# A change to a kernel

A Trainium2 kernel in raw Bass. Each change is traced through the code before it is run; then its result is given, and at the end why.

## The inputs

From the reference program:

~~~python
kernel_name = 'mk_prb_d1_jaxref_r8_01c802'
~~~

The reference program's inputs, by name, type and shape:

~~~text
L0_attn_x: float32 [32, 256, 128]
L0_attn_wq: float32 [128, 1024]
L0_attn_wk: float32 [128, 256]
L0_attn_wv: float32 [128, 256]
L0_attn_wr: float32 [128, 64]
L0_attn_wo: float32 [1024, 128]
L0_ffn_Win: float32 [128, 64]
L0_ffn_bin_: float32 [64]
L0_ffn_W1: float32 [64, 16]
L0_ffn_b1: float32 [64, 16]
L0_ffn_W2: float32 [64, 16]
L0_ffn_b2: float32 [64]
L0_ffn_Wout: float32 [64, 128]
L0_ffn_bout: float32 [128]
~~~

## The kernel

This version passes the check below.

~~~python
import concourse.bass as bass
from concourse import mybir
from contextlib import ExitStack
import numpy as np
B, N, E = 32, 256, 128
NH, NKV, D, ND = 16, 4, 64, 4
HP = NH // 2
NB = N // 128
F = D // 2
M, INNER = 64, 16
SCALE = float(D) ** -0.5
BIG = 1.0e9
EPS = 1.0e-5
ROUND = 12582912.0
TURN = 6.283185
C_ID, C_TRI, C_BEFORE, C_FREQ, C_COLS = 0, 128, 256, 384, 385
def shape_constants():
    c = np.zeros((128, C_COLS), np.float32)
    row, col = np.arange(128)[:, None], np.arange(128)[None, :]
    c[:, C_ID:C_ID + 128] = row == col
    c[:, C_TRI:C_TRI + 128] = np.where(col > row, -BIG, 0.0)
    c[:, C_BEFORE:C_BEFORE + 128] = row < col
    freq = 1.0 / 10000.0 ** (np.arange(0, D, 2, dtype=np.float64) / D)
    c[:, C_FREQ] = (freq / (2 * np.pi)).astype(np.float32)[np.arange(128) % F]
    return c
def routed_attention_block(nc, x, wq, wk, wv, wr, wo, Win, bin_, W1, b1, W2, b2, Wout, bout, consts, out):
    fp32, bf16 = mybir.dt.float32, mybir.dt.bfloat16
    ALU, ACT, AX = mybir.AluOpType, mybir.ActivationFunctionType, mybir.AxisListType
    ctx = ExitStack()
    with ctx:
        def sb(name, shape, dt=fp32):
            return ctx.enter_context(nc.sbuf_tensor(name, shape, dt))
        def sem(name):
            return ctx.enter_context(nc.semaphore(name))
        cst = sb("cst", [128, C_COLS])
        ident = cst[:, C_ID:C_ID + 128]
        ident_bf = sb("ident_bf", [128, 128], bf16)
        before_bf = sb("before_bf", [128, 128], bf16)
        ones_bf = sb("ones_bf", [128, 128], bf16)
        causal0 = sb("causal0", [128, 2, 128])
        causal1 = sb("causal1", [128, 2, 256])
        quarter = sb("quarter", [128, 1])
        eps = sb("eps", [128, 1])
        wq_sb = sb("wq_sb", [128, NH * D])
        wq_rot = sb("wq_rot", [128, NH * D])
        wk_two = sb("wk_two", [128, NKV, 2, D])
        wk_rot = sb("wk_rot", [128, NKV, 2, D])
        wv_sb = sb("wv_sb", [128, NKV * D])
        wr_sb = sb("wr_sb", [128, NH * ND])
        wo_sb = sb("wo_sb", [128, HP, E])
        win_sb = sb("win_sb", [128, M])
        wout_sb = sb("wout_sb", [128, NB, E])
        bin_sb = sb("bin_sb", [128, 1])
        b2_sb = sb("b2_sb", [128, 1])
        w1_sb = sb("w1_sb", [128, INNER])
        b1_sb = sb("b1_sb", [128, INNER])
        w2_sb = sb("w2_sb", [128, INNER])
        bout_sb = sb("bout_sb", [128, E])
        mean = sb("mean", [128, B * NB])
        rstd = sb("rstd", [128, B * NB])
        va, vb, vc = (sb(n, [128, B * NB]) for n in ("va", "vb", "vc"))
        x_ln = sb("x_ln", [128, 2, NB, E])
        x_res = sb("x_res", [128, 2, NB, E])
        xn = sb("xn", [128, NB, E])
        xnT = sb("xnT", [128, 2, N])
        lg = sb("lg", [128, NB * NH, ND])
        ge0 = sb("ge0", [128, NB * NH, 3])
        ge1 = sb("ge1", [128, NB * NH, 2])
        ge2 = sb("ge2", [128, NB * NH, 1])
        win = sb("win", [128, NB * NH, ND])
        mem = sb("mem", [128, NB * NH, ND])
        mem_bf = sb("mem_bf", [128, NB * NH, ND], bf16)
        low = sb("low", [128, NB * NH, 1])
        slot = sb("slot", [128, 2, NB * NH, ND])
        sel = sb("sel", [128, NB * NH, 2, ND])
        sv = sb("sv", [128, NB * NH, 2])
        se = sb("se", [128, NB * NH, 2])
        smax = sb("smax", [128, NB * NH, 1])
        ssum = sb("ssum", [128, NB * NH, 1])
        wslot = sb("wslot", [128, 2, NB, NH, 2])
        pos_bf = sb("pos_bf", [128, NB * NH, 2], bf16)
        code = sb("code", [64, 2, 2, 2 * N])
        turns = sb("turns", [128, 2, 2 * N])
        whole = sb("whole", [128, 2, 2 * N])
        cs = sb("cs", [128, 2, HP, 2, 2 * N])
        prod = sb("prod", [128, 2, 2, 2 * N])
        rot = sb("rot", [128, 2, 2, 2 * N])
        qk = sb("qk", [128, 2, 2, 2, 2 * N])
        neg_s = sb("neg_s", [128, 2, 3, 512])
        neg_max = sb("neg_max", [128, 2, 4])
        expd = sb("expd", [128, 2, 3, 512])
        total = sb("total", [128, 2, 4])
        recip = sb("recip", [128, 2, 4])
        coef = sb("coef", [128, 2, 4])
        sums = sb("sums", [128, 2, 768])
        probs = sb("probs", [128, 2, 384])
        probsT = sb("probsT", [128, 2, 384])
        v_sb = sb("v_sb", [128, 2, NB, NKV * D])
        yT = sb("yT", [128, HP, N])
        sT = sb("sT", [128, 128])
        hT = sb("hT", [128, 4, 128])
        gT = sb("gT", [128, 2, 128])
        part = sb("part", [128, NB, E])
        res = sb("res", [128, 2, NB, E])
        wk_in = prod[:, 0, 0, 0:NKV * D]
        st = expd[:, 0, 0, 0:B * NB * 6].rearrange("p (t c) -> p t c", c=6)
        def pb(name):
            return ctx.enter_context(nc.psum_tensor(name, [128, 512], fp32))
        p_score = [pb(f"p_score{u}") for u in range(3)]
        p_q, p_k, p_misc, p_pt, p_y = (pb(n) for n in ("p_q", "p_k", "p_misc", "p_pt", "p_y"))
        consts_in, weights_in = sem("consts_in"), sem("weights_in")
        x_all_in, norm_step, std_ready = sem("x_all_in"), sem("norm_step"), sem("std_ready")
        norm_sync, weights_made, consts_made = sem("norm_sync"), sem("weights_made"), sem("consts_made")
        zeroed, stats_read = sem("zeroed"), sem("stats_read")
        x_ln_in = [sem("x_ln_in0"), sem("x_ln_in1")]
        x_res_in = [sem("x_res_in0"), sem("x_res_in1")]
        stored = [sem("stored0"), sem("stored1")]
        xn_made, xnT_mm, xnT_made = sem("xn_made"), sem("xnT_mm"), sem("xnT_made")
        logits_mm, logits_made, sT_made = sem("logits_mm"), sem("logits_made"), sem("sT_made")
        route_step, mem_made, slot_made, slot_exp = sem("route_step"), sem("mem_made"), sem("slot_made"), sem("slot_exp")
        diff_made, wslot_made = sem("diff_made"), sem("wslot_made")
        pos_mm, pos_sel, pos_made = sem("pos_mm"), sem("pos_sel"), sem("pos_made")
        code_mm, code_made = sem("code_mm"), sem("code_made")
        v_mm, v_made = sem("v_mm"), sem("v_made")
        turn_mm, turn_made, whole_made = sem("turn_mm"), sem("turn_made"), sem("whole_made")
        frac_made, abs_made, table_made = sem("frac_made"), sem("abs_made"), sem("table_made")
        q_mm, k_mm, q_prod, k_prod = sem("q_mm"), sem("k_mm"), sem("q_prod"), sem("k_prod")
        rot_made = sem("rot_made")
        qk_in = [sem("qk_in0"), sem("qk_in1")]
        score_mm, score_neg, exp_made, slots_added = sem("score_mm"), sem("score_neg"), sem("exp_made"), sem("slots_added")
        coef_step, probs_made, pt_mm, pt_made = sem("coef_step"), sem("probs_made"), sem("pt_mm"), sem("pt_made")
        y_mm, yT_made = sem("y_mm"), sem("yT_made")
        relu_made, g_step = sem("relu_made"), sem("g_step")
        pe_waited, dve_waited = sem("pe_waited"), sem("dve_waited")
        out_mm, out_read, out_made = sem("out_mm"), sem("out_read"), sem("out_made")
        WEIGHT_LOADS = 7 + 6 * NB
        x_tok = x.rearrange("b (n p) e -> p b n e", p=128)
        out_tok = out.rearrange("b (n p) e -> p b n e", p=128)
        def wait(eng, s, value):
            if not (isinstance(value, int) and value <= 0):
                eng.wait_ge(s, value)
        def first(b):
            return isinstance(b, int) and b == 0
        def loads_of(b, par):
            return b * 8 + (16 - 8 * par)
        def body(eng, steps, prologue):
            prologue()
            steps(0, 0, True)
            with eng.Fori(0, (B - 2) // 2) as i:
                steps(i * 2 + 1, 1, True)
                steps(i * 2 + 2, 0, True)
            steps(B - 1, 1, False)
        def lagged(b, k, lag):
            g = k - lag
            if g < 0:
                return b - 1, g + NH, not first(b)
            return b, g, g < NH
        block = ctx.enter_context(nc.Block())
        @block.sync
        def _(sp):
            def load_ln(nb, par):
                wait(sp, xn_made, nb - 1)
                sp.dma_start(x_ln[:, par], x_tok[:, bass.ds(nb, 1)]).then_inc(x_ln_in[par], 16)
            def place(b, hp, par):
                H, r = b * HP + hp, hp % 2
                wait(sp, rot_made, 2 * H + 2)
                wait(sp, score_mm, 6 * H - 6)
                if hp == 0:
                    sp.wait_ge(code_made, 2 * b + 2)
                for h in range(2):
                    sp.dma_start(qk[64 * h:64 * h + 64, r, :, h, :], rot[64 * h:64 * h + 64, r]).then_inc(qk_in[r], 16)
                    head = 2 * hp + h
                    c0 = 64 - 64 * h
                    sp.dma_start(qk[c0:c0 + ND, r, :, h, :], code[ND * head:ND * head + ND, par]).then_inc(qk_in[r], 16)
            def prologue():
                sp.dma_start(cst[:, :], consts).then_inc(consts_in, 16)
                stage = cs[:, 1].rearrange("p a b c -> p (a b c)").rearrange("p (t n e) -> p t n e", t=B, n=NB)
                for q in range(4):
                    sp.dma_start(stage[:, 8 * q:8 * q + 8], x_tok[:, 8 * q:8 * q + 8]).then_inc(x_all_in, 16)
                sp.dma_start(wq_sb[:, :], wq).then_inc(weights_in, 16)
                sp.dma_start(wk_in, wk).then_inc(weights_in, 16)
                sp.dma_start(wv_sb[:, :], wv).then_inc(weights_in, 16)
                sp.dma_start(wr_sb[:, :], wr).then_inc(weights_in, 16)
                sp.dma_start(wo_sb[:, :, :], wo.rearrange("(h p) e -> p h e", p=128)).then_inc(weights_in, 16)
                sp.dma_start(win_sb[:, :], Win).then_inc(weights_in, 16)
                sp.dma_start(bout_sb[:, :], bout.rearrange("(o e) -> o e", o=1).broadcast_to([128, E])).then_inc(weights_in, 16)
                col = lambda v: v.rearrange("(m o) -> m o", o=1)
                for blk in range(NB):
                    rows = slice(64 * blk, 64 * blk + 64)
                    for dst, src in ((w1_sb, W1), (b1_sb, b1), (w2_sb, W2)):
                        sp.dma_start(dst[rows, :], src).then_inc(weights_in, 16)
                    sp.dma_start(bin_sb[rows, :], col(bin_)).then_inc(weights_in, 16)
                    sp.dma_start(b2_sb[rows, :], col(b2)).then_inc(weights_in, 16)
                load_ln(0, 0)
                sp.dma_start(x_res[:, 0], x_tok[:, 0:1]).then_inc(x_res_in[0], 16)
                sp.wait_ge(zeroed, 2)
                for blk in range(NB):
                    sp.dma_start(wout_sb[64 * blk:64 * blk + 64, blk, :], Wout).then_inc(weights_in, 16)
                place(0, 0, 0)
            def steps(b, par, more):
                for k in range(NH):
                    if k == 0 and more:
                        load_ln(b + 1, 1 - par)
                    if k == 6:
                        if not first(b):
                            sp.wait_ge(out_made, b)
                            sp.dma_start(out_tok[:, bass.ds(b - 1, 1)], res[:, 1 - par]).then_inc(stored[1 - par], 16)
                        if more:
                            if not first(b):
                                sp.wait_ge(stored[1 - par], loads_of(b - 1, 1 - par))
                            sp.dma_start(x_res[:, 1 - par], x_tok[:, bass.ds(b + 1, 1)]).then_inc(x_res_in[1 - par], 16)
                    if k % 2 == 0 and k < NH - 2:
                        place(b, k // 2 + 1, par)
                    if k == NH - 2 and more:
                        place(b + 1, 0, 1 - par)
            body(sp, steps, prologue)
            sp.wait_ge(out_made, B)
            sp.dma_start(out_tok[:, B - 1:B], res[:, (B - 1) % 2]).then_inc(stored[(B - 1) % 2], 16)
            sp.wait_ge(stored[0], 16 * (B // 2))
            sp.wait_ge(stored[1], 16 * (B // 2))
        @block.tensor
        def _(pe):
            mm = nc.tensor.matmul
            def transpose_x(nb, par):
                pe.wait_ge(xn_made, nb + 1)
                wait(pe, turn_made, HP * nb)
                for blk in range(NB):
                    last = nc.tensor.transpose(p_misc[:, 128 * blk:128 * blk + 128], xn[:, blk, :], ident)
                last.then_inc(xnT_mm, 1)
            def logits(nb, par):
                pe.wait_ge(xnT_made, nb + 1)
                for blk in range(NB):
                    mm(p_misc[:, 64 * blk:64 * blk + 64], xnT[:, par, 128 * blk:128 * blk + 128], wr_sb[:, :],
                       start=True, stop=True)
                for blk in range(NB):
                    last = mm(p_misc[64 * blk:64 * blk + 64, 128:256], win_sb[:, :],
                              xnT[:, par, 128 * blk:128 * blk + 128], start=True, stop=True)
                last.then_inc(logits_mm, 1)
            def values(nb, par):
                pe.wait_ge(logits_made, nb + 1)
                pe.wait_ge(sT_made, nb + 1)
                wait(pe, out_read, nb - 1)
                for blk in range(NB):
                    last = mm(p_misc[:, 256 * blk:256 * blk + 256], xnT[:, par, 128 * blk:128 * blk + 128],
                              wv_sb[:, :], start=True, stop=True)
                last.then_inc(v_mm, 1)
            def positions(nb, par):
                pe.wait_ge(mem_made, nb + 1)
                pe.wait_ge(v_made, nb + 1)
                m = mem_bf[:, :, :].rearrange("p (n h) d -> p n (h d)", n=NB)
                mm(p_misc[:, 0:64], before_bf[:, :], m[:, 0], start=True, stop=True)
                mm(p_misc[:, 64:128], ones_bf[:, :], m[:, 0], start=True, stop=False)
                mm(p_misc[:, 64:128], before_bf[:, :], m[:, 1], start=False, stop=True).then_inc(pos_mm, 1)
            def codes(nb, par):
                pe.wait_ge(slot_made, nb + 1)
                pe.wait_ge(pos_sel, nb + 1)
                pe.sem_inc(pe_waited, 1)
                for s in range(2):
                    for blk in range(NB):
                        at = 256 * s + 128 * blk
                        last = nc.tensor.transpose(p_misc[0:64, at:at + 128], slot[:, s, NH * blk:NH * blk + NH, :].rearrange("p h d -> p (h d)"), ident)
                last.then_inc(code_mm, 1)
            def turn(nb, hp):
                if hp == 0:
                    pe.wait_ge(pos_made, nb + 1)
                    pe.wait_ge(code_made, 2 * nb + 2)
                wait(pe, turn_made, HP * nb + hp)
                for s in range(2):
                    for blk in range(NB):
                        at = 256 * s + 128 * blk
                        for h in range(2):
                            one = pos_bf[:, NH * blk + 2 * hp + h, s:s + 1].broadcast_to([128, D])
                            last = mm(p_misc[64 * h:64 * h + 64, at:at + 128], one, ident_bf[:, :], start=True, stop=True)
                last.then_inc(turn_mm, 1)
            def project(b, hp, par):
                H = b * HP + hp
                pe.wait_ge(xnT_made, b + 1)
                wait(pe, q_prod, H)
                mm(p_q[:, 0:256], wq_sb[:, 128 * hp:128 * hp + 128], xnT[:, par], start=True, stop=True)
                mm(p_q[:, 256:512], wq_rot[:, 128 * hp:128 * hp + 128], xnT[:, par], start=True, stop=True).then_inc(q_mm, 1)
                if hp % 2 == 0:
                    wait(pe, k_prod, H)
                    kv = hp // 2
                    mm(p_k[:, 0:256], wk_two[:, kv].rearrange("p a d -> p (a d)"), xnT[:, par], start=True, stop=True)
                    mm(p_k[:, 256:512], wk_rot[:, kv].rearrange("p a d -> p (a d)"), xnT[:, par],
                       start=True, stop=True).then_inc(k_mm, 1)
            def scores(b, g):
                G, h, r = b * NH + g, g % 2, (g // 2) % 2
                H_in_ring = b * (HP // 2) + g // 4
                if h == 0:
                    pe.wait_ge(qk_in[r], 64 * H_in_ring + 64)
                q, key = qk[:, r, 0, h, :], qk[:, r, 1, h, :].rearrange("p (t j) -> p t j", t=2)
                wait(pe, score_neg, 3 * G - 2)
                for s in range(2):
                    last = mm(p_score[0][:, 256 * s:256 * s + 256], q[:, 256 * s:256 * s + 128], key[:, :, 0:128],
                              start=True, stop=True)
                last.then_inc(score_mm, 1)
                for s in range(2):
                    wait(pe, score_neg, 3 * G - 1 + s)
                    mm(p_score[1 + s][:, :], q[:, 256 * s + 128:256 * s + 256], key, start=True, stop=True).then_inc(score_mm, 1)
            def transpose_probs(b, g):
                G = b * NH + g
                pe.wait_ge(probs_made, G + 1)
                wait(pe, pt_made, G)
                for j in range(3):
                    last = nc.tensor.transpose(p_pt[:, 128 * j:128 * j + 128], probs[:, g % 2, 128 * j:128 * j + 128], ident)
                last.then_inc(pt_mm, 1)
            def mix_values(b, g, par):
                G, h, kv = b * NH + g, g % 2, g // (NH // NKV)
                pe.wait_ge(pt_made, G + 1)
                pe.wait_ge(v_made, b + 1)
                if h == 0:
                    wait(pe, yT_made, b * HP + g // 2)
                rows, vs = slice(64 * h, 64 * h + 64), slice(D * kv, D * kv + D)
                mm(p_y[rows, 0:256], v_sb[:, par, 0, vs], probsT[:, g % 2, 0:256], start=True, stop=False)
                mm(p_y[rows, 128:256], v_sb[:, par, 1, vs], probsT[:, g % 2, 256:384], start=False, stop=True).then_inc(y_mm, 1)
            def project_out(b, par, *bank_read):
                for s, value in bank_read:
                    pe.wait_ge(s, value)
                pe.wait_ge(yT_made, HP * b + HP)
                pe.wait_ge(g_step, INNER * (b + 1))
                for blk in range(NB):
                    o = p_misc[:, 128 * blk:128 * blk + 128]
                    for hp in range(HP):
                        mm(o, yT[:, hp, 128 * blk:128 * blk + 128], wo_sb[:, hp, :], start=(hp == 0), stop=False)
                    last = mm(o, gT[:, par, :], wout_sb[:, blk, :], start=False, stop=True)
                last.then_inc(out_mm, 1)
            def prologue():
                pe.wait_ge(consts_in, 16)
                pe.wait_ge(consts_made, 3)
                pe.wait_ge(weights_in, 16 * WEIGHT_LOADS)
                pe.wait_ge(weights_made, 5)
                transpose_x(0, 0)
                logits(0, 0)
                values(0, 0)
                positions(0, 0)
                codes(0, 0)
                for hp in range(HP):
                    turn(0, hp)
                project(0, 0, 0)
                project(0, 1, 0)
            def steps(b, par, more):
                for k in range(NH + (0 if more else 3)):
                    if k < NH:
                        scores(b, k)
                    lb, g, there = lagged(b, k, 2)
                    if there:
                        transpose_probs(lb, g)
                    lb, g, there = lagged(b, k, 3)
                    if there:
                        mix_values(lb, g, par if k >= 3 else 1 - par)
                    if k < NH and k % 2 == 1:
                        hp = (k + 3) // 2
                        if hp < HP:
                            project(b, hp, par)
                        elif more:
                            project(b + 1, hp - HP, 1 - par)
                    if more and k == 0:
                        transpose_x(b + 1, 1 - par)
                    if more and k == 1:
                        logits(b + 1, 1 - par)
                    if k == 3 and not first(b):
                        project_out(b - 1, 1 - par, *(((logits_made, b + 2), (sT_made, b + 2)) if more else ((turn_made, HP * B),)))
                    if more and k == 3:
                        values(b + 1, 1 - par)
                        positions(b + 1, 1 - par)
                    if more and k == 5:
                        codes(b + 1, 1 - par)
                    if more and 6 <= k < 10:
                        turn(b + 1, 2 * (k - 6))
                        turn(b + 1, 2 * (k - 6) + 1)
            body(pe, steps, prologue)
            project_out(B - 1, (B - 1) % 2, (out_read, B - 1))
        @block.scalar
        def _(act):
            fn = nc.scalar.activation
            def keep_xT(nb, par):
                act.wait_ge(xnT_mm, nb + 1)
                wait(act, q_mm, HP * (nb - 1))
                fn(xnT[:, par], p_misc[:, 0:256], ACT.Copy).then_inc(xnT_made, 1)
            def keep_logits(nb):
                act.wait_ge(logits_mm, nb + 1)
                wait(act, wslot_made, nb)
                wait(act, relu_made, INNER * nb)
                fn(lg[:, :, :].rearrange("p a d -> p (a d)"), p_misc[:, 0:128], ACT.Copy).then_inc(logits_made, 1)
                fn(sT[:, :], p_misc[:, 128:256], ACT.Identity, bias=bin_sb[:, 0:1]).then_inc(sT_made, 1)
            def keep_values(nb, par):
                act.wait_ge(v_mm, nb + 1)
                wait(act, y_mm, NH * (nb - 1))
                fn(v_sb[:, par].rearrange("p n d -> p (n d)"), p_misc[:, :], ACT.Copy).then_inc(v_made, 1)
            def slot_exps(nb):
                act.wait_ge(diff_made, nb + 1)
                wait(act, wslot_made, nb)
                fn(se[:, :, :], sv[:, :, :], ACT.Exp).then_inc(slot_exp, 1)
            def keep_codes(nb, par):
                act.wait_ge(code_mm, nb + 1)
                for r in range(2):
                    wait(act, qk_in[r], 64 * (HP // 2) * (nb - 1))
                fn(code[:, par, 0, :], p_misc[0:64, :], ACT.Copy, scale=-1.0, bias=1.0).then_inc(code_made, 1)
                fn(code[:, par, 1, :], p_misc[0:64, :], ACT.Copy, scale=-BIG).then_inc(code_made, 1)
            def keep_turns(nb, hp):
                act.wait_ge(turn_mm, HP * nb + hp + 1)
                wait(act, frac_made, HP * nb + hp - 1)
                fn(turns[:, hp % 2], p_misc[:, :], ACT.Copy, scale=cst[:, C_FREQ:C_FREQ + 1]).then_inc(turn_made, 1)
            def trig(nb, par):
                act.wait_ge(abs_made, HP * (nb + 1))
                act.wait_ge(frac_made, HP * (nb + 1))
                cos, sin = cs[:, par, :, 0, :], cs[:, par, :, 1, :]
                fn(cos, cos, ACT.Sin, bias=quarter[:, 0:1], scale=-TURN).then_inc(table_made, 1)
                fn(sin, sin, ACT.Sin, scale=TURN).then_inc(table_made, 1)
            def relus(nb, js):
                for j in js:
                    act.wait_ge(sT_made, nb + 1)
                    wait(act, g_step, INNER * nb + j - 3)
                    fn(hT[:, j % 4], sT[:, :], ACT.Relu, bias=b1_sb[:, j:j + 1], scale=w1_sb[:, j:j + 1]).then_inc(relu_made, 1)
            def exps(b, g):
                G, r = b * NH + g, g % 2
                act.wait_ge(score_neg, 3 * G + 1)
                wait(act, slots_added, 2 * G - 3)
                wait(act, probs_made, G - 1)
                for s in range(2):
                    last = fn(expd[:, r, 0, 256 * s:256 * s + 256], neg_s[:, r, 0, 256 * s:256 * s + 256], ACT.Exp,
                              bias=neg_max[:, r, s:s + 1], scale=-1.0, accum_out=total[:, r, s:s + 1])
                last.then_inc(exp_made, 1)
                wait(act, slots_added, 2 * G - 2)
                for s in range(2):
                    act.wait_ge(score_neg, 3 * G + 2 + s)
                    fn(expd[:, r, 1 + s, :], neg_s[:, r, 1 + s, :], ACT.Exp, bias=neg_max[:, r, 2 + s:3 + s], scale=-1.0,
                       accum_out=total[:, r, 2 + s:3 + s]).then_inc(exp_made, 1)
            def keep_probsT(b, g):
                G = b * NH + g
                act.wait_ge(pt_mm, G + 1)
                wait(act, y_mm, G - 1)
                fn(probsT[:, g % 2], p_pt[:, 0:384], ACT.Copy).then_inc(pt_made, 1)
            def keep_yT(b, hp):
                act.wait_ge(y_mm, 2 * (b * HP + hp) + 2)
                if hp == 0:
                    wait(act, out_mm, b)
                fn(yT[:, hp], p_y[:, 0:256], ACT.Copy).then_inc(yT_made, 1)
            def prologue():
                act.wait_ge(norm_sync, 1)
                fn(vc[:, :], vb[:, :], ACT.Sqrt, bias=eps[:, 0:1]).then_inc(std_ready, 1)
                keep_xT(0, 0)
                keep_logits(0)
                keep_values(0, 0)
                slot_exps(0)
                keep_codes(0, 0)
                for hp in range(HP):
                    keep_turns(0, hp)
                trig(0, 0)
                relus(0, range(INNER))
            def steps(b, par, more):
                for k in range(NH + (0 if more else 3)):
                    lb, g, there = lagged(b, k, 1)
                    if there:
                        exps(lb, g)
                    lb, g, there = lagged(b, k, 2)
                    if there:
                        keep_probsT(lb, g)
                    lb, g, there = lagged(b, k, 3)
                    if there and g % 2 == 1:
                        keep_yT(lb, g // 2)
                    if not more:
                        continue
                    if k == 0:
                        keep_xT(b + 1, 1 - par)
                    if k == 1:
                        keep_logits(b + 1)
                    if k == 3:
                        keep_values(b + 1, 1 - par)
                        slot_exps(b + 1)
                    if k == 5:
                        keep_codes(b + 1, 1 - par)
                    if 6 <= k < 10:
                        keep_turns(b + 1, 2 * (k - 6))
                        keep_turns(b + 1, 2 * (k - 6) + 1)
                    if k == 10:
                        trig(b + 1, 1 - par)
                    if 11 <= k < 15:
                        relus(b + 1, range(4 * (k - 11), 4 * (k - 11) + 4))
            body(act, steps, prologue)
        @block.vector
        def _(dve):
            tt, ts, stt = nc.vector.tensor_tensor, nc.vector.tensor_scalar, nc.vector.scalar_tensor_tensor
            lgv = lg[:, :, :]
            def norm(nb, par):
                dve.wait_ge(x_ln_in[par], loads_of(nb, par))
                wait(dve, xnT_mm, nb)
                for blk in range(NB):
                    t = nb * NB + blk
                    last = ts(xn[:, blk, :], x_ln[:, par, blk, :], mean[:, bass.ds(t, 1)], rstd[:, bass.ds(t, 1)],
                              ALU.subtract, ALU.mult)
                last.then_inc(xn_made, 1)
            def route(nb, par, part):
                STEPS = 12
                count = [0 if part == 0 else 10]
                def step(ins):
                    count[0] += 1
                    ins.then_inc(route_step, 1)
                    dve.wait_ge(route_step, nb * STEPS + count[0])
                if part == 0:
                    dve.wait_ge(logits_made, nb + 1)
                    wait(dve, pos_mm, nb)
                    wait(dve, code_mm, nb)
                    l = lambda a, b_: lgv[:, :, a:b_]
                    tt(ge0[:, :, :], l(0, 1).broadcast_to([128, NB * NH, 3]), l(1, 4), ALU.is_ge)
                    tt(ge1[:, :, :], l(1, 2).broadcast_to([128, NB * NH, 2]), l(2, 4), ALU.is_ge)
                    step(tt(ge2[:, :, :], l(2, 3), l(3, 4), ALU.is_ge))
                    tt(win[:, :, 0:1], ge0[:, :, 0:1], ge0[:, :, 1:2], ALU.add)
                    tt(win[:, :, 1:2], ge1[:, :, 0:1], ge1[:, :, 1:2], ALU.add)
                    step(tt(win[:, :, 2:4], ge0[:, :, 1:3], ge1[:, :, :], ALU.add))
                    tt(win[:, :, 0:1], win[:, :, 0:1], ge0[:, :, 2:3], ALU.add)
                    tt(win[:, :, 1:2], win[:, :, 1:2], ge0[:, :, 0:1], ALU.subtract)
                    tt(win[:, :, 2:3], win[:, :, 2:3], ge2[:, :, :], ALU.subtract)
                    step(tt(win[:, :, 3:4], win[:, :, 3:4], ge2[:, :, :], ALU.add))
                    for n, (op, bound) in enumerate(((ALU.is_ge, 2.0), (ALU.is_ge, 1.0), (ALU.is_le, 0.0), (ALU.is_le, 1.0))):
                        last = ts(mem[:, :, n:n + 1], win[:, :, n:n + 1], bound, None, op)
                    step(last)
                    nc.vector.tensor_copy(mem_bf[:, :, :], mem[:, :, :]).then_inc(mem_made, 1)
                    nc.vector.tensor_copy(slot[:, 0, :, 0:1], mem[:, :, 0:1])
                    tt(slot[:, 0, :, 1:2], mem[:, :, 1:2], mem[:, :, 0:1], ALU.is_gt)
                    step(tt(low[:, :, :], mem[:, :, 0:1], mem[:, :, 1:2], ALU.add))
                    step(tt(slot[:, 0, :, 2:3], mem[:, :, 2:3], low[:, :, :], ALU.is_gt))
                    step(tt(slot[:, 1], mem[:, :, :], slot[:, 0], ALU.subtract))
                    ins = tt(sel[:, :, 0, :], slot[:, 0], lgv, ALU.mult)
                    ins.then_inc(slot_made, 1)
                    step(tt(sel[:, :, 1, :], slot[:, 1], lgv, ALU.mult))
                    step(nc.vector.tensor_reduce(sv[:, :, :], sel[:, :, :, :], AX.X, ALU.add))
                    step(tt(smax[:, :, :], sv[:, :, 0:1], sv[:, :, 1:2], ALU.max))
                    assert count[0] == 10
                    tt(sv[:, :, :], sv[:, :, :], smax[:, :, :].broadcast_to([128, NB * NH, 2]), ALU.subtract).then_inc(diff_made, 1)
                else:
                    dve.wait_ge(slot_exp, nb + 1)
                    step(tt(ssum[:, :, :], se[:, :, 0:1], se[:, :, 1:2], ALU.add))
                    step(nc.vector.reciprocal(ssum[:, :, :], ssum[:, :, :]))
                    w = wslot[:, par].rearrange("p n h s -> p (n h) s")
                    tt(w, se[:, :, :], ssum[:, :, :].broadcast_to([128, NB * NH, 2]), ALU.mult).then_inc(wslot_made, 1)
                    dve.wait_ge(pos_mm, nb + 1)
                    pos = p_misc[:, 0:128].rearrange("p (a d) -> p a d", d=ND)
                    tt(sel[:, :, 0, :], pos, slot[:, 0], ALU.mult)
                    tt(sel[:, :, 1, :], pos, slot[:, 1], ALU.mult).then_inc(pos_sel, 1)
                    dve.wait_ge(pos_sel, nb + 1)
                    with nc.allow_low_precision(reason="positions are integers below 256, exact in bf16"):
                        nc.vector.tensor_reduce(pos_bf[:, :, :], sel[:, :, :, :], AX.X, ALU.add).then_inc(pos_made, 1)
            def rounds(nb, hp):
                dve.wait_ge(turn_made, HP * nb + hp + 1)
                wait(dve, frac_made, HP * nb + hp - 1)
                ts(whole[:, hp % 2], turns[:, hp % 2], ROUND, -ROUND, ALU.add, ALU.add).then_inc(whole_made, 1)
            def absolutes(nb, par, hp):
                dve.wait_ge(frac_made, HP * nb + hp + 1)
                stt(cs[:, par, hp, 0, :], cs[:, par, hp, 1, :], -1.0, cs[:, par, hp, 1, :], ALU.mult, ALU.max).then_inc(abs_made, 1)
            def rotate(b, hp, par):
                H = b * HP + hp
                dve.wait_ge(table_made, 2 * b + 2)
                table = cs[:, par, hp].rearrange("p c (s i) -> p c s i", s=2)
                for what, (bank, mm_done, n, prod_done) in enumerate(((p_q, q_mm, H + 1, q_prod),
                                                                      (p_k, k_mm, b * (HP // 2) + hp // 2 + 1, k_prod))):
                    dve.wait_ge(mm_done, n)
                    wait(dve, rot_made, 2 * H - 1 + what)
                    for c in range(2):
                        last = tt(prod[:, what, c].rearrange("p (s i) -> p s i", s=2),
                                  bank[:, 256 * c:256 * c + 256].rearrange("p (o i) -> p o i", o=1).broadcast_to([128, 2, N]),
                                  table[:, c], ALU.mult)
                    last.then_inc(prod_done, 1)
            def negate(b, g):
                G, r = b * NH + g, g % 2
                ttr = nc.vector.tensor_tensor_reduce
                dve.wait_ge(score_mm, 3 * G + 1)
                wait(dve, exp_made, 3 * G - 5)
                dve.sem_inc(dve_waited, 1)
                for s in range(2):
                    cols = slice(256 * s, 256 * s + 256)
                    last = ttr(out=neg_s[:, r, 0, cols], in0=p_score[0][:, cols], in1=causal0[:, :, :].rearrange("p t j -> p (t j)"),
                               scale=-SCALE, scalar=3.0e38, op0=ALU.add, op1=ALU.min, accum_out=neg_max[:, r, s:s + 1])
                last.then_inc(score_neg, 1)
                for s in range(2):
                    dve.wait_ge(score_mm, 3 * G + 2 + s)
                    wait(dve, exp_made, 3 * G - 4 + s)
                    dve.sem_inc(dve_waited, 1)
                    ttr(out=neg_s[:, r, 1 + s, :], in0=p_score[1 + s][:, :], in1=causal1[:, :, :].rearrange("p t j -> p (t j)"),
                        scale=-SCALE, scalar=3.0e38, op0=ALU.add, op1=ALU.min,
                        accum_out=neg_max[:, r, 2 + s:3 + s]).then_inc(score_neg, 1)
            def combine(b, g, par):
                G, r = b * NH + g, g % 2
                dve.wait_ge(exp_made, 3 * G + 3)
                nc.vector.reciprocal(recip[:, r], total[:, r]).then_inc(coef_step, 1)
                dve.wait_ge(coef_step, 4 * G + 1)
                tt(coef[:, r].rearrange("p (n s) -> p n s", n=NB), wslot[:, par, :, g, :],
                   recip[:, r].rearrange("p (n s) -> p n s", n=NB), ALU.mult).then_inc(coef_step, 1)
                dve.wait_ge(coef_step, 4 * G + 2)
                dve.wait_ge(slots_added, 2 * G + 2)
                wait(dve, pt_mm, G - 1)
                p0, p1 = probs[:, r, 0:128], probs[:, r, 128:384]
                ts(p0, sums[:, r, 0:128], coef[:, r, 0:1], None, ALU.mult).then_inc(coef_step, 1)
                ts(p1, sums[:, r, 256:512], coef[:, r, 2:3], None, ALU.mult).then_inc(coef_step, 1)
                dve.wait_ge(coef_step, 4 * G + 3)
                stt(p0, sums[:, r, 128:256], coef[:, r, 1:2], p0, ALU.mult, ALU.add)
                dve.wait_ge(coef_step, 4 * G + 4)
                stt(p1, sums[:, r, 512:768], coef[:, r, 3:4], p1, ALU.mult, ALU.add).then_inc(probs_made, 1)
            def gate(nb, par, js):
                for j in js:
                    dve.wait_ge(relu_made, INNER * nb + j + 1)
                    if j == 0:
                        wait(dve, out_mm, nb - 1)
                        ts(gT[:, par], hT[:, 0], w2_sb[:, 0:1], b2_sb[:, 0:1], ALU.mult, ALU.add).then_inc(g_step, 1)
                    else:
                        dve.wait_ge(g_step, INNER * nb + j)
                        stt(gT[:, par], hT[:, j % 4], w2_sb[:, j:j + 1], gT[:, par], ALU.mult, ALU.add).then_inc(g_step, 1)
            def finish(b, par):
                dve.wait_ge(out_mm, b + 1)
                dve.wait_ge(x_res_in[par], loads_of(b, par))
                tt(part[:, :, :], p_misc[:, 0:256].rearrange("p (n e) -> p n e", n=NB), x_res[:, par], ALU.add).then_inc(out_read, 1)
                dve.wait_ge(out_read, b + 1)
                for blk in range(NB):
                    last = tt(res[:, par, blk, :], part[:, blk, :], bout_sb[:, :], ALU.add)
                last.then_inc(out_made, 1)
            def prologue():
                dve.wait_ge(consts_in, 16)
                for dst, src in ((ident_bf, ident), (before_bf, cst[:, C_BEFORE:C_BEFORE + 128])):
                    nc.vector.tensor_copy(dst[:, :], src).then_inc(consts_made, 1)
                nc.vector.memset(ones_bf[:, :], 1.0).then_inc(consts_made, 1)
                nc.vector.memset(quarter[:, :], float(np.pi / 2))
                nc.vector.memset(eps[:, :], EPS)
                nc.vector.memset(causal1[:, :, 0:128], 0.0)
                nc.vector.memset(slot[:, :, :, :], 0.0)
                tri = cst[:, C_TRI:C_TRI + 128]
                for t in range(2):
                    nc.vector.tensor_copy(causal0[:, t], tri)
                    nc.vector.tensor_copy(causal1[:, t, 128:256], tri)
                dve.wait_ge(x_all_in, 64)
                stage = cs[:, 1].rearrange("p a b c -> p (a b c)")
                with dve.Fori(0, B * NB // 8) as i:
                    for t in range(8):
                        tile = i * 8 + t
                        nc.vector.bn_stats(st[:, bass.ds(tile, 1), :].rearrange("p a b -> p (a b)"),
                                           stage[:, bass.ds(tile * 128, 128)]).then_inc(stats_read, 1)
                dve.wait_ge(stats_read, B * NB)
                c = [0]
                def step(ins):
                    c[0] += 1
                    ins.then_inc(norm_step, 1)
                    dve.wait_ge(norm_step, c[0])
                me, m2e, mo, m2o = st[:, :, 1], st[:, :, 2], st[:, :, 4], st[:, :, 5]
                tt(va[:, :], me, mo, ALU.subtract)
                step(tt(vb[:, :], m2e, m2o, ALU.add))
                step(tt(va[:, :], va[:, :], va[:, :], ALU.mult))
                step(tt(mean[:, :], me, mo, ALU.add))
                step(ts(mean[:, :], mean[:, :], 0.5, None, ALU.mult))
                step(stt(va[:, :], va[:, :], E / 4.0, vb[:, :], ALU.mult, ALU.add))
                ts(vb[:, :], va[:, :], 1.0 / E, None, ALU.mult).then_inc(norm_sync, 1)
                dve.wait_ge(norm_sync, 1)
                step(ts(va[:, :], vb[:, :], EPS, None, ALU.add))
                dve.wait_ge(std_ready, 1)
                step(nc.vector.reciprocal(rstd[:, :], vc[:, :]))
                step(tt(vb[:, :], rstd[:, :], rstd[:, :], ALU.mult))
                step(tt(vb[:, :], vb[:, :], va[:, :], ALU.mult))
                step(ts(vb[:, :], vb[:, :], -0.5, 1.5, ALU.mult, ALU.add))
                step(tt(rstd[:, :], rstd[:, :], vb[:, :], ALU.mult))
                norm(0, 0)
                route(0, 0, 0)
                route(0, 0, 1)
                for hp in range(HP):
                    rounds(0, hp)
                    if hp >= 1:
                        absolutes(0, 0, hp - 1)
                absolutes(0, 0, HP - 1)
                rotate(0, 0, 0)
                dve.wait_ge(weights_in, 16 * WEIGHT_LOADS)
                gate(0, 0, range(INNER))
            def steps(b, par, more):
                for k in range(NH + (0 if more else 2)):
                    lb, g, there = lagged(b, k, 2)
                    if there:
                        combine(lb, g, par if k >= 2 else 1 - par)
                    if k < NH and k % 2 == 0:
                        hp = (k + 2) // 2
                        if hp < HP:
                            rotate(b, hp, par)
                        elif more:
                            rotate(b + 1, 0, 1 - par)
                    if k < NH:
                        negate(b, k)
                    if k == 3 and not first(b):
                        finish(b - 1, 1 - par)
                    if not more:
                        continue
                    if k == 0:
                        norm(b + 1, 1 - par)
                    if k == 1:
                        route(b + 1, 1 - par, 0)
                    if k == 4:
                        route(b + 1, 1 - par, 1)
                    if 6 <= k < 10:
                        rounds(b + 1, 2 * (k - 6))
                        rounds(b + 1, 2 * (k - 6) + 1)
                    if 7 <= k < 11:
                        absolutes(b + 1, 1 - par, 2 * (k - 7))
                        absolutes(b + 1, 1 - par, 2 * (k - 7) + 1)
                    if 12 <= k:
                        gate(b + 1, 1 - par, range(4 * (k - 12), 4 * (k - 12) + 4))
            body(dve, steps, prologue)
            finish(B - 1, (B - 1) % 2)
        @block.gpsimd
        def _(pool):
            tt = nc.gpsimd.tensor_tensor
            def part_turns(nb, par, hp):
                pool.wait_ge(whole_made, HP * nb + hp + 1)
                wait(pool, k_prod, HP * (nb - 1))
                tt(cs[:, par, hp, 1, :], turns[:, hp % 2], whole[:, hp % 2], ALU.subtract).then_inc(frac_made, 1)
            def add_rotated(b, hp):
                H, r = b * HP + hp, hp % 2
                wait(pool, qk_in[r], 64 * (b * (HP // 2) + hp // 2))
                for what, prod_done in enumerate((q_prod, k_prod)):
                    pool.wait_ge(prod_done, H + 1)
                    tt(rot[:, r, what], prod[:, what, 0], prod[:, what, 1], ALU.add).then_inc(rot_made, 1)
            def add_slots(b, g):
                G, r = b * NH + g, g % 2
                pool.wait_ge(exp_made, 3 * G + 1)
                wait(pool, probs_made, G - 1)
                e = expd[:, r, 0].rearrange("p (s t j) -> p s t j", s=2, t=2)
                tt(sums[:, r, 0:256].rearrange("p (s j) -> p s j", s=2), e[:, :, 0], e[:, :, 1], ALU.add).then_inc(slots_added, 1)
                pool.wait_ge(exp_made, 3 * G + 3)
                tt(sums[:, r, 256:768].rearrange("p (s j) -> p s j", s=2), expd[:, r, 1:3, 0:256], expd[:, r, 1:3, 256:512],
                   ALU.add).then_inc(slots_added, 1)
            def prologue():
                nc.gpsimd.memset(wout_sb[:, :, :], 0.0).then_inc(zeroed, 1)
                nc.gpsimd.memset(qk[:, :, :, :, :], 0.0).then_inc(zeroed, 1)
                pool.wait_ge(weights_in, 16 * WEIGHT_LOADS)
                halves = lambda t: t.rearrange("p (h c f) -> p h c f", c=2, f=F)
                q_from, q_to = halves(wq_sb[:, :]), halves(wq_rot[:, :])
                nc.gpsimd.tensor_scalar(q_to[:, :, 0], q_from[:, :, 1], -1.0, None, ALU.mult).then_inc(weights_made, 1)
                nc.gpsimd.tensor_copy(q_to[:, :, 1], q_from[:, :, 0]).then_inc(weights_made, 1)
                k_from = halves(wk_in)
                both = lambda v: v.rearrange("p h (o f) -> p h o f", o=1).broadcast_to([128, NKV, 2, v.shape[-1]])
                nc.gpsimd.tensor_copy(wk_two[:, :, :, :], both(wk_in.rearrange("p (h d) -> p h d", h=NKV))).then_inc(weights_made, 1)
                nc.gpsimd.tensor_scalar(wk_rot[:, :, :, 0:F], both(k_from[:, :, 1]), -1.0, None, ALU.mult).then_inc(weights_made, 1)
                nc.gpsimd.tensor_copy(wk_rot[:, :, :, F:D], both(k_from[:, :, 0])).then_inc(weights_made, 1)
                for hp in range(HP):
                    part_turns(0, 0, hp)
                add_rotated(0, 0)
            def steps(b, par, more):
                for k in range(NH + (0 if more else 1)):
                    lb, g, there = lagged(b, k, 1)
                    if there:
                        add_slots(lb, g)
                    if k < NH and k % 2 == 0:
                        hp = (k + 2) // 2
                        if hp < HP:
                            add_rotated(b, hp)
                        elif more:
                            add_rotated(b + 1, 0)
                    if more and 6 <= k < 10:
                        part_turns(b + 1, 1 - par, 2 * (k - 6))
                        part_turns(b + 1, 1 - par, 2 * (k - 6) + 1)
            body(pool, steps, prologue)
_INS = ["L0_attn_x", "L0_attn_wq", "L0_attn_wk", "L0_attn_wv", "L0_attn_wr", "L0_attn_wo", "L0_ffn_Win", "L0_ffn_bin_",
        "L0_ffn_W1", "L0_ffn_b1", "L0_ffn_W2", "L0_ffn_b2", "L0_ffn_Wout", "L0_ffn_bout"]
def kernel(**inputs):
    import numpy as _np
    import concourse.bacc as _bacc
    from concourse import mybir as _mybir
    from concourse.bass_utils import run_bass_kernel_spmd as _run
    nc = _bacc.Bacc("TRN2", target_bir_lowering=False, num_devices=1)
    arrays, args = {}, []
    for name in _INS:
        a = _np.ascontiguousarray(inputs[name])
        arrays[f"in_{name}_dram"] = a
        args.append(nc.dram_tensor(f"in_{name}_dram", a.shape, _mybir.dt.from_np(a.dtype), kind="ExternalInput").ap())
    arrays["shape_constants"] = shape_constants()
    args.append(nc.dram_tensor("shape_constants", (128, C_COLS), _mybir.dt.float32, kind="ExternalInput").ap())
    args.append(nc.dram_tensor("out_0_dram", (B, N, E), _mybir.dt.float32, kind="ExternalOutput").ap())
    routed_attention_block(nc, *args)
    r = _run(nc, [arrays], core_ids=[0])
    return r.results[0]["out_0_dram"]
~~~

## The check

Each version is built for the chip and then run in the instruction-level simulator with its race detector on. The run must end, and the outputs must be finite and agree with the reference within bounds. A version can fail by a data race, a semaphore race, a deadlock, NaN or inf, wrong values, a read of memory that it has not written, or a refusal by the build. The simulator fills memory that was never written with NaN and refuses most reads of bytes that still belong to an earlier tile.

## Change 1, to the kernel above

~~~diff
--- before.py
+++ after.py
@@ -201,7 +201,7 @@
                 for k in range(NH):
                     if k == 0 and more:
                         load_ln(b + 1, 1 - par)
-                    if k == 6:
+                    if k == 7:
                         if not first(b):
                             sp.wait_ge(out_made, b)
                             sp.dma_start(out_tok[:, bass.ds(b - 1, 1)], res[:, 1 - par]).then_inc(stored[1 - par], 16)
@@ -340,15 +340,17 @@
                 project(0, 0, 0)
                 project(0, 1, 0)
             def steps(b, par, more):
-                for k in range(NH + (0 if more else 3)):
+                for k in range(NH + (0 if more else 4)):
+                    if more and 7 <= k < 11:
+                        turn(b + 1, 2 * (k - 7))
                     if k < NH:
                         scores(b, k)
-                    lb, g, there = lagged(b, k, 2)
+                    lb, g, there = lagged(b, k, 3)
                     if there:
                         transpose_probs(lb, g)
-                    lb, g, there = lagged(b, k, 3)
+                    lb, g, there = lagged(b, k, 4)
                     if there:
-                        mix_values(lb, g, par if k >= 3 else 1 - par)
+                        mix_values(lb, g, par if k >= 4 else 1 - par)
                     if k < NH and k % 2 == 1:
                         hp = (k + 3) // 2
                         if hp < HP:
@@ -359,16 +361,15 @@
                         transpose_x(b + 1, 1 - par)
                     if more and k == 1:
                         logits(b + 1, 1 - par)
-                    if k == 3 and not first(b):
+                    if k == 4 and not first(b):
                         project_out(b - 1, 1 - par, *(((logits_made, b + 2), (sT_made, b + 2)) if more else ((turn_made, HP * B),)))
-                    if more and k == 3:
+                    if more and k == 5:
                         values(b + 1, 1 - par)
                         positions(b + 1, 1 - par)
-                    if more and k == 5:
+                    if more and k == 6:
                         codes(b + 1, 1 - par)
-                    if more and 6 <= k < 10:
-                        turn(b + 1, 2 * (k - 6))
-                        turn(b + 1, 2 * (k - 6) + 1)
+                    if more and 7 <= k < 11:
+                        turn(b + 1, 2 * (k - 7) + 1)
             body(pe, steps, prologue)
             project_out(B - 1, (B - 1) % 2, (out_read, B - 1))
         @block.scalar
@@ -450,14 +451,16 @@
                 trig(0, 0)
                 relus(0, range(INNER))
             def steps(b, par, more):
-                for k in range(NH + (0 if more else 3)):
+                for k in range(NH + (0 if more else 4)):
+                    if more and 7 <= k < 11:
+                        keep_turns(b + 1, 2 * (k - 7))
                     lb, g, there = lagged(b, k, 1)
                     if there:
                         exps(lb, g)
-                    lb, g, there = lagged(b, k, 2)
+                    lb, g, there = lagged(b, k, 3)
                     if there:
                         keep_probsT(lb, g)
-                    lb, g, there = lagged(b, k, 3)
+                    lb, g, there = lagged(b, k, 4)
                     if there and g % 2 == 1:
                         keep_yT(lb, g // 2)
                     if not more:
@@ -466,18 +469,18 @@
                         keep_xT(b + 1, 1 - par)
                     if k == 1:
                         keep_logits(b + 1)
-                    if k == 3:
+                    if k == 5:
                         keep_values(b + 1, 1 - par)
                         slot_exps(b + 1)
-                    if k == 5:
+                    if k == 6:
                         keep_codes(b + 1, 1 - par)
-                    if 6 <= k < 10:
-                        keep_turns(b + 1, 2 * (k - 6))
-                        keep_turns(b + 1, 2 * (k - 6) + 1)
-                    if k == 10:
+                    if 7 <= k < 11:
+                        keep_turns(b + 1, 2 * (k - 7) + 1)
+                    if k == 12:
                         trig(b + 1, 1 - par)
-                    if 11 <= k < 15:
-                        relus(b + 1, range(4 * (k - 11), 4 * (k - 11) + 4))
+                    if k in (2, 3, 4, 8):
+                        j = (2, 3, 4, 8).index(k)
+                        relus(b + 1, range(4 * j, 4 * j + 4))
             body(act, steps, prologue)
         @block.vector
         def _(dve):
@@ -669,18 +672,18 @@
                 gate(0, 0, range(INNER))
             def steps(b, par, more):
                 for k in range(NH + (0 if more else 2)):
-                    lb, g, there = lagged(b, k, 2)
-                    if there:
-                        combine(lb, g, par if k >= 2 else 1 - par)
+                    if k < NH:
+                        negate(b, k)
                     if k < NH and k % 2 == 0:
                         hp = (k + 2) // 2
                         if hp < HP:
                             rotate(b, hp, par)
                         elif more:
                             rotate(b + 1, 0, 1 - par)
-                    if k < NH:
-                        negate(b, k)
-                    if k == 3 and not first(b):
+                    lb, g, there = lagged(b, k, 2)
+                    if there:
+                        combine(lb, g, par if k >= 2 else 1 - par)
+                    if k == 5 and not first(b):
                         finish(b - 1, 1 - par)
                     if not more:
                         continue
@@ -688,16 +691,17 @@
                         norm(b + 1, 1 - par)
                     if k == 1:
                         route(b + 1, 1 - par, 0)
-                    if k == 4:
+                    if k == 6:
                         route(b + 1, 1 - par, 1)
-                    if 6 <= k < 10:
-                        rounds(b + 1, 2 * (k - 6))
-                        rounds(b + 1, 2 * (k - 6) + 1)
-                    if 7 <= k < 11:
-                        absolutes(b + 1, 1 - par, 2 * (k - 7))
-                        absolutes(b + 1, 1 - par, 2 * (k - 7) + 1)
-                    if 12 <= k:
-                        gate(b + 1, 1 - par, range(4 * (k - 12), 4 * (k - 12) + 4))
+                    if 8 <= k < 12:
+                        rounds(b + 1, 2 * (k - 8))
+                        rounds(b + 1, 2 * (k - 8) + 1)
+                    if 9 <= k < 13:
+                        absolutes(b + 1, 1 - par, 2 * (k - 9))
+                        absolutes(b + 1, 1 - par, 2 * (k - 9) + 1)
+                    if k in (3, 4, 5, 9):
+                        j = (3, 4, 5, 9).index(k)
+                        gate(b + 1, 1 - par, range(4 * j, 4 * j + 4))
             body(dve, steps, prologue)
             finish(B - 1, (B - 1) % 2)
         @block.gpsimd
@@ -749,9 +753,9 @@
                             add_rotated(b, hp)
                         elif more:
                             add_rotated(b + 1, 0)
-                    if more and 6 <= k < 10:
-                        part_turns(b + 1, 1 - par, 2 * (k - 6))
-                        part_turns(b + 1, 1 - par, 2 * (k - 6) + 1)
+                    if more and 8 <= k < 12:
+                        part_turns(b + 1, 1 - par, 2 * (k - 8))
+                        part_turns(b + 1, 1 - par, 2 * (k - 8) + 1)
             body(pool, steps, prologue)
 _INS = ["L0_attn_x", "L0_attn_wq", "L0_attn_wk", "L0_attn_wv", "L0_attn_wr", "L0_attn_wo", "L0_ffn_Win", "L0_ffn_bin_",
         "L0_ffn_W1", "L0_ffn_b1", "L0_ffn_W2", "L0_ffn_b2", "L0_ffn_Wout", "L0_ffn_bout"]
~~~

### Trace

1. Hunks, in the diff's order.
- Sync: the store/`x_res` block moves from k=6 to k=7 (`out_made`, `stored`, `x_res_in`).
- PE: loop tail 3→4. `transpose_probs` lag 2→3 and `mix_values` lag 3→4 (`p_pt`, `probsT`, `p_y`). Even turns go to the top of steps 7..10 and odd turns to their end. `project_out` 3→4, `values`/`positions` 3→5, `codes` 5→6 (all `p_misc`).
- ACT: tail 4. Even `keep_turns` go to the top of steps 7..10, ahead of `exps`, and odd ones to the end. `keep_probsT` lag 3, `keep_yT` lag 4, `keep_values`/`slot_exps` k=5, `keep_codes` k=6, `trig` k=12, `relus` at k=2,3,4,8.
- DVE: the order is now `negate`, `rotate`, `combine`. `finish` k=5, `route` part 1 k=6, `rounds` 8..11, `absolutes` 9..12, `gate` at 3,4,5,9.
- Pool: `part_turns` moves to 8..11, still after `add_slots` and `add_rotated`.

2. Do the longer probability lags lose a buffer? `combine` of g writes `probs[:, g%2]` after `wait(dve, pt_mm, G - 1)`, so the transpose of g-2 has finished. `keep_probsT` waits `y_mm` at G-1, which covers `mix_values` of g-2. `transpose_probs` waits `pt_made` at G for `p_pt`. At PE k=4, `transpose_probs(1)` needs `combine(1)`, which is DVE k=3. The rings hold, and the final step drains: k=19 gives g=16 at lag 3 (absent) and g=15 at lag 4.

3. Does `gate` at DVE k=3 cycle with `project_out` at PE k=4? For nb=b+1, j=0 waits `out_mm` at b. PE k=4 first runs `scores(4)`, needing `negate(3)`, which now stands earlier in DVE k=3. It then runs `transpose_probs(1)`, needing `combine(1)`, also before `gate`. `mix_values(0)` needs `pt_made` from ACT k=3 ahead of `relus`. `keep_yT(b-1,7)` is also in ACT k=3 before `relus(4..7)`. So PE reaches `project_out`, `out_mm` rises, and both gate and relus continue. For b=0 that wait is absent. `relus` j=7 asks for g_step 16nb+4, given by `gate` j=3; j=11 asks for 16nb+8, given by DVE k=4. The hT ring is guarded by this same wait.

4. Who holds `p_misc` between k=4 and k=6? `project_out` waits `logits_made` and `sT_made` at b+2. `values(b+1)` waits `out_read` at b, set by `finish(b-1)` in DVE k=5 after `negate(5)`, whose scores precede `values` on PE. `positions` waits `v_made`, and `codes` waits `pos_sel`. `v_sb` is overwritten only after `y_mm` reaches 16b, met by the last mix at PE k=3. No unordered access appears.

5. Does the late route chain close? DVE k=6 part 1 needs `slot_exp` from ACT k=5. ACT k=5 needs `v_mm` from PE k=5, which needs DVE k=5. PE k=6 `codes` needs `pos_sel` from DVE k=6, preceded there by `negate(6)`, whose scores come first in PE k=6. `keep_codes` follows on ACT k=6. Then turn(0) at the head of PE k=7 has `pos_made` and `code_made`. This part progresses.

6. The sync move: at k=7 `out_made` at b comes from DVE k=5, and `place(b,4)` has already been issued at k=6. The `x_res` load still follows the finish that read that half. That closes on `sp.wait_ge(out_made, b)`.

7. Now the turns, b=0, nb=1. The prologue leaves `frac_made` = 8, `turn_made` = 8 and `whole_made` = 8. ACT k=7 starts with `keep_turns(1,0)`, waiting `frac_made` 7, which passes. It then runs `exps(0,6)`, bringing `exp_made` to 21, and ends with `keep_turns(1,1)`, waiting `frac_made` 8, which passes; `turn_made` is 10.

8. ACT k=8 starts with `keep_turns(b + 1, 2 * (k - 7))` = hp 2. Its line `wait(act, frac_made, HP * nb + hp - 1)` asks for 8+2-1 = 9. Who supplies the ninth? Only `part_turns(1,·,0)` on Pool, now at k=8. What stands before it in Pool k=8? `lagged(b, 8, 1)` gives g=7, so `add_slots(0,7)` runs first, and its first line is `pool.wait_ge(exp_made, 3 * G + 1)` = 22. After g=6 the counter is 21. The 22nd increment is in `exps(0,7)`, which ACT issues at k=8 only after `keep_turns(1,2)`.

9. Could another path free it? DVE k=8 can run `negate(8)`: it waits for `exp_made` 19, 20 and 21, all present. PE k=8 `turn(1,2)` wants `turn_made` 10, present, so `scores(0,8)` runs. `rounds(1,0)` raises `whole_made` to 9, but Pool is stopped before the wait that would consume it. Pool reaches k=8 because its k=7 `add_slots(0,6)` wants at most 21. No other engine increments `frac_made` or `exp_made`. Each engine's waits are met in its own stream order, so neither ACT nor Pool can look past its stopped wait.

10. Did the previous placement have this cycle? There `keep_turns(1,2)` stood at k=7 after `exps(0,6)`, and Pool had `part_turns` for 0 and 1 at k=6. The new lead of the even turn over `exps`, with `part_turns` moved to k=8, creates it.

11. Remaining places: `trig` at k=12 would follow `absolutes` 6 and 7 at DVE k=12 in the right order, and `gate` at k=9 follows `relus` at k=8. Neither is reached past the stop.

12. Weighing: no race or semaphore ambiguity was found in b=0, k=0..7. The circular wait between ACT (`frac_made` ≥ 9, ahead of `exps(0,7)`) and Pool (`exp_made` ≥ 22, ahead of `part_turns(1,0)`) holds on every schedule in the first step. The forecast is a hang at b=0, k=8.

Verdict before the run: it deadlocks (chance of passing: 3 in 100).

### Result

The version deadlocked.

~~~text
DeadlockException: Deadlock detected!
simulate(): machine quiescent with 41 timeline(s) still parked — deadlock:
  core 0 I-111: parked on SemWait { wait: SyncWait { sync_type: semaphore, id: 145, ant_name: Some("rot_made"), wait_mode: sem_ge_imm, wait_value: Some(12), wait_reg: None }, receive_overhead_ns: 0 }
  core 0 I-2870: parked on SemWait { wait: SyncWait { sync_type: semaphore, id: 138, ant_name: Some("frac_made"), wait_mode: sem_ge_imm, wait_value: Some(9), wait_reg: None }, receive_overhead_ns: 8 }
  core 0 I-5284: parked on SemWait { wait: SyncWait { sync_type: semaphore, id: 148, ant_name: Some("score_mm"), wait_mode: sem_ge_imm, wait_value: Some(28), wait_reg: None }, receive_overhead_ns: 11 }
  core 0 I-805: parked on SemWait { wait: SyncWait { sync_type: semaphore, id: 136, ant_name: Some("turn_made"), wait_mode: sem_ge_imm, wait_value: Some(11), wait_reg: None }, receive_overhead_ns: 29 }
[cut]
~~~

## Trying a fix

Step 8: I-2870's `frac_made` 9 is `keep_turns(1,2)` on ACT; `turn_made` 11 is PE's next turn. The message is cut before any Pool wait. `part_turns` must precede `add_slots`; moving it on Pool keeps the early even turns, and mends k=9 and k=10 too.

~~~diff
--- before.py
+++ after.py
@@ -745,4 +745,7 @@
             def steps(b, par, more):
                 for k in range(NH + (0 if more else 1)):
+                    if more and 8 <= k < 12:
+                        part_turns(b + 1, 1 - par, 2 * (k - 8))
+                        part_turns(b + 1, 1 - par, 2 * (k - 8) + 1)
                     lb, g, there = lagged(b, k, 1)
                     if there:
@@ -754,7 +757,4 @@
                         elif more:
                             add_rotated(b + 1, 0)
-                    if more and 8 <= k < 12:
-                        part_turns(b + 1, 1 - par, 2 * (k - 8))
-                        part_turns(b + 1, 1 - par, 2 * (k - 8) + 1)
             body(pool, steps, prologue)
 _INS = ["L0_attn_x", "L0_attn_wq", "L0_attn_wk", "L0_attn_wv", "L0_attn_wr", "L0_attn_wo", "L0_ffn_Win", "L0_ffn_bin_",
~~~

At k=8 Pool then needs only `whole_made` 9 and 10. DVE reaches those `rounds` with `exp_made` 21 and `slots_added` 14, both from earlier steps, so ACT passes on to `exps(0,7)`. The new risk is that `add_slots` and `add_rotated` now stand behind `rounds` of the same step; `combine` and `rotate` there need only earlier Pool work. A second fault after k=8, never executed so far, remains possible but looks unlikely. Chance of passing: 88 in 100.

The patched version passed the check.

The pass confirms that with `part_turns` first in Pool steps 8 to 11 the run ends within the bounds; it was not run on a chip. The patch cures the cycle. It gives up `add_slots` and `add_rotated` running before that step's `rounds`. Moving the odd `part_turns` too is more order than ACT's even turns ask for. The change's other hunks passed together and were not tested singly.

## Why change 1 failed

The deciding rule comes from the code: each engine meets its waits in its own stream order, so a count that an engine waits for must not depend, even through another engine, on work that the waiting engine issues only after that wait. Before the change every `keep_turns` stood after its step's `exps`, so the `exp_made` count for Pool's `add_slots` of that step did not depend on those `keep_turns`. A chip would hang too: these are real semaphore waits, and the Trainium skill's page on debugging hangs names unsatisfiable waits as a cause.

The trace in hindsight. The forecast of a hang was right. Step 8 decided it, and step 9 closed the other ways out.

Step 9 stops at `rounds(1,0)`. `rounds(1,1)` also runs, since `turn_made` is 10, so DVE reaches `negate(9)`, in line with the parked `score_mm` 28.

The parked values confirm that k=8 was reached, so the moved `gate`, `values` and `codes` of steps 3 to 6 did not hang in the first block. Step 11's `trig` and `gate` at k=9 were not reached in the failing run; the patched version leaves them where they stood and passed.

To carry over. When work is moved between numbered steps on several engines, recompute, for each wait that moved or whose producer moved, which step of the producing engine gives that count, and what that engine waits for before it. An item put ahead of `exps` must not need a count that its producer gives only after the same step's `exps`.
